# A change to a kernel

A Trainium2 kernel in Tile. Each change is traced through the code before it is run; then its result is given, and at the end why.

## The kernel

This version passes the check below. Parts that the changes do not touch are left out, as marked.

~~~python
from contextlib import ExitStack, contextmanager
import numpy as np
import concourse.bacc as bacc
import concourse.bass as bass
import concourse.tile as tile
from concourse import mybir
from concourse.bass_utils import run_bass_kernel_spmd as run_spmd
F32 = mybir.dt.float32
BF16 = mybir.dt.bfloat16
F32R = mybir.dt.float32r
I32 = mybir.dt.int32
AF = mybir.ActivationFunctionType
ALU = mybir.AluOpType
AX = mybir.AxisListType
P = 128
NB, S, D = 2, 512, 512
NT = NB * S // P
NC = S // P
KD = D // P
# ... lines 20 to 22 left out
NH, HP, NG = 128, 64, 8
# ... lines 24 to 26 left out
AH, AKV, HD = 32, 8, 16
BOT, RDIM, NSLOT, VB = 64, 48, 128, 32
BIG = 1e30
# ... lines 30 to 38 left out
class Kernel:
    def __init__(self, tc, ctx, a, out):
# ... lines 41 to 43 left out
        self.xpool = ctx.enter_context(tc.tile_pool(name="xpool", bufs=1))
        self.dram = ctx.enter_context(
            tc.tile_pool(name="scratch", bufs=1, space=bass.MemoryType.DRAM)
# ... lines 47 to 49 left out
        self.ident = masks[:, 0, :]
        self.upper = masks[:, 1, :]
        self.below = masks[:, 2, :]
# ... lines 53 to 63 left out
    def ssm_const(self):
        with self.tc.tile_pool(name="ssm_const", bufs=1) as pool:
            self.sc = pool
            self.small = pool.tile([P, 80 * 5 + 2 * NPT + KD], F32, name="small")
            self.later = pool.tile([P, S], F32, name="later")
# ... lines 69 to 71 left out
    def weights(self, name, w, w2):
        with (
            self.tc.tile_pool(name=f"w_{name}", bufs=w) as self.wpool,
            self.tc.tile_pool(name=f"w2_{name}", bufs=w2) as self.w2pool,
# ... lines 76 to 78 left out
    def banks(self, name, **tags):
        with ExitStack() as ctx:
            self.psum = {
                tag: ctx.enter_context(
                    self.tc.tile_pool(name=f"{name}_{tag}", bufs=n, space=bass.MemoryType.PSUM)
# ... lines 84 to 87 left out
    def ps(self, tag, shape, name):
        if tag not in self.psum:
            tag = "s"
        return self.psum[tag].tile(shape, F32, tag=tag, name=name)
# ... lines 92 to 99 left out
    def norm_parts(self, tag, each=None, gain=None):
        nc, pool = self.nc, self.npool
        mv = pool.tile([P, NT, 2], F32, tag="mv", name=f"mv_{tag}", bufs=2)
        rstd = pool.tile([P, NT], F32, tag="rstd", name=f"rstd_{tag}", bufs=2)
        hT = [
            self.xpool.tile([P, KD, S], F32, tag=f"hT{b}", name=f"hT{b}_{tag}")
            for b in range(NB)
        ]
        done = {}
        def start(t):
            st = pool.tile([P, 6], F32, tag="bnst", name=f"bnst_{tag}{t}", bufs=3)
            nc.vector.bn_stats(out=st, in_=self.x[t])
            nc.vector.bn_aggr(out=mv[:, t, :], in_=st)
            r = rstd[:, t : t + 1]
            nc.scalar.activation(r, mv[:, t, 1:2], AF.Sqrt, bias=self.eps[:, 0:1])
            nc.vector.reciprocal(r, r)
            h = pool.tile([P, D], F32, tag="h", name=f"h_{tag}{t}", bufs=3)
            nc.vector.tensor_scalar(
                out=h, in0=self.x[t], scalar1=mv[:, t, 0:1], scalar2=r,
                op0=ALU.subtract, op1=ALU.mult,
            )
            done[t] = h if each is None else each(t, h)
        def turn(t):
            h = done.pop(t)
            pt = self.ps("tr", [P, KD, P], f"hps_{tag}{t}")
            for k in range(KD):
                nc.tensor.transpose(pt[:, k, :], h[:, k * P : (k + 1) * P], self.ident)
            c = t % NC
            dst = hT[t // NC][:, :, c * P : (c + 1) * P]
            if gain is None:
                nc.scalar.copy(dst, pt)
            else:
                nc.vector.tensor_tensor(
                    out=dst, in0=pt, in1=gain.unsqueeze(2).to_broadcast([P, KD, P]), op=ALU.mult
                )
        return hT, start, turn
    def norm(self, tag, each=None, gain=None):
        hT, start, turn = self.norm_parts(tag, each, gain)
        for t in range(NT):
            start(t)
            turn(t)
        return hT
# ... lines 142 to 155 left out
    def unpack_in(self, pool, which, ht):
# ... lines 157 to 161 left out
        for half in range(2):
            rows = slice(half * 64, half * 64 + 64)
            nc.sync.dma_start(out=wi[rows], in_=q)
            nc.sync.dma_start(out=sc[rows], in_=s[half].partition_broadcast(64))
        wt = self.wpool.tile([P, KD, P], F32, tag="w", name=f"w{which}_{ht}")
        for half in range(2):
            rows = slice(half * 64, half * 64 + 64)
# ... lines 169 to 171 left out
    def unpack_out(self, pool, ht):
# ... lines 173 to 176 left out
        for qd in range(4):
            rows = slice(qd * 32, qd * 32 + 32)
# ... lines 179 to 185 left out
        wt = self.w2pool.tile([P, D], F32, tag="w2", name=f"w2_{ht}")
        nc.vector.tensor_tensor(out=wt, in0=wi, in1=sc, op=ALU.mult)
        return wt
    def ffn(self, n, then=None):
        tc, nc = self.tc, self.nc
        first = n == 0
# ... lines 192 to 208 left out
        with tc.tile_pool(name=f"ffn{n}", bufs=2) as pool:
            hT = self.norm(f"f{n}")
# ... lines 211 to 231 left out
            with self.in_order():
                parts = then() if then is not None else None
                for t in range(NT):
                    b, c = divmod(t, NC)
                    po = self.ps("mm", [P, D], f"fo{n}_{t}")
                    for ht in range(NHT):
                        nc.tensor.matmul(
                            po, lhsT=act[ht][:, b, c * P : (c + 1) * P], rhs=w2[ht],
                            start=ht == 0, stop=ht == NHT - 1,
                        )
                    nc.vector.scalar_tensor_tensor(
                        out=self.x[t], in0=po, scalar=0.25, in1=self.x[t],
                        op0=ALU.mult, op1=ALU.add,
                    )
                    if parts is not None:
                        hT, start, turn = parts
                        start(t)
                        if t > 0:
                            turn(t - 1)
            return parts
# ... lines 252 to 254 left out
    def ssm(self, hT, start, turn):
        tc, nc = self.tc, self.nc
        self.hT, self.turn = hT, turn
        with ExitStack() as ctx:
            self.sp = ctx.enter_context(tc.tile_pool(name="ssm", bufs=1))
            ctx.enter_context(self.banks("psum_s", tr=1, dd=1, po=4, mm=1, y=1))
            ctx.enter_context(self.in_order())
            self.steps = [
                Step(g, b, q) for g in range(NG) for b in range(NB) for q in range(PAIRS)
# ... lines 264 to 266 left out
            for n in range(len(self.steps) + 2):
                self.period(n)
    def ssm_norm(self):
        nc, small, a = self.nc, self.small, self.a
        nc.sync.dma_start(out=small, in_=a["ssm_small"])
        nc.sync.dma_start(out=self.later, in_=a["later"])
# ... lines 273 to 280 left out
        def each(t, h):
            nc.gpsimd.tensor_tensor(out=self.x[t], in0=self.x[t], in1=h, op=ALU.add)
            sq = self.sc.tile([P, D], F32, tag="sqn", name=f"sqn{t}", bufs=2)
            m = ms[:, t : t + 1]
            nc.scalar.activation(sq, h, AF.Square, accum_out=m)
            nc.scalar.activation(m, m, AF.Sqrt, bias=self.eps[:, 0:1], scale=1.0 / D)
# ... lines 287 to 289 left out
        return self.norm_parts("s", each, small[:, 400 + 2 * NPT :])
    def dt_z(self, b):
        nc, (z, e, o) = self.nc, self.zeo
        bs = slice(b * NC, (b + 1) * NC)
        pz = self.ps("mm" if b else "y", [P, NC, NH], f"pz{b}")
        for c in range(NC):
            for k in range(KD):
                nc.tensor.matmul(
                    pz[:, c, :], lhsT=self.hT[b][:, k, c * P : (c + 1) * P],
                    rhs=self.wdt[:, k, :], start=k == 0, stop=k == KD - 1,
                )
        nc.vector.tensor_tensor(
            out=z[:, bs, :], in0=pz, in1=self.bias[:, 0:1, :].to_broadcast([P, NC, NH]), op=ALU.add
        )
        nc.scalar.activation(e[:, bs, :], z[:, bs, :], AF.Abs)
        nc.scalar.activation(e[:, bs, :], e[:, bs, :], AF.Exp, scale=-1.0)
        nc.vector.tensor_scalar(
            out=o[:, bs, :], in0=e[:, bs, :], scalar1=1.0, scalar2=None, op0=ALU.add
        )
    def dt_log(self, b):
        nc = self.nc
        bs = slice(b * NC, (b + 1) * NC)
        z, e, o = (v[:, bs, :] for v in self.zeo)
        nc.scalar.activation(self.dt[:, bs, :], o, AF.Ln)
    def dt_over(self, b):
        nc = self.nc
        bs = slice(b * NC, (b + 1) * NC)
        z, e, o = (v[:, bs, :] for v in self.zeo)
        nc.vector.scalar_tensor_tensor(
            out=e, in0=o, scalar=-1.0, in1=e, op0=ALU.add, op1=ALU.subtract
        )
        nc.vector.reciprocal(o, o)
    def dt_rest(self, b):
        nc = self.nc
        bs = slice(b * NC, (b + 1) * NC)
# ... lines 325 to 327 left out
        nc.vector.tensor_tensor(out=dt, in0=dt, in1=e, op=ALU.subtract)
        nc.vector.scalar_tensor_tensor(
            out=dt, in0=z, scalar=0.0, in1=dt, op0=ALU.max, op1=ALU.add
# ... lines 331 to 335 left out
    def decay(self, b, name, tag):
        nc = self.nc
        bs = slice(b * NC, (b + 1) * NC)
        m = {"start": self.upper, "dt_end": self.below, "whole": self.ones}[name]
        pd = self.ps(tag, [P, NC, NH], f"pd_{name}{b}")
        nc.tensor.matmul(pd, lhsT=m, rhs=self.zeo[1][:, bs, :], start=True, stop=True)
        d = self.dec[name][:, bs, :]
        nc.scalar.activation(d, pd, AF.Exp)
        if name == "dt_end":
            nc.vector.tensor_tensor(out=d, in0=d, in1=self.dt[:, bs, :], op=ALU.mult)
    def row(self, b, i, tag):
        nc = self.nc
        z, e, o = self.zeo
        v, to = (z, e) if i else (e, o)
        pt = self.ps(tag, [P, NC, P], f"rt{i}_{b}")
        for c in range(NC):
            nc.tensor.transpose(pt[:, c, :], v[:, b * NC + c, :], self.ident)
        to = to[:, b * NC : (b + 1) * NC, :].rearrange("p c t -> p (c t)")
        nc.vector.tensor_copy(to, pt.rearrange("p c t -> p (c t)"))
        nc.sync.dma_start(out=self.rows[b][:, i, :], in_=to)
    def ssm_setup(self):
        nc, sp = self.nc, self.sp
        self.rows = [
            self.dram.tile([NH, 2, S], F32, name=f"rows{b}", tag=f"rows{b}") for b in range(NB)
# ... lines 360 to 366 left out
        nc.scalar.activation(self.bias[:, 1, :], self.bias[:, 1, :], AF.Exp)
        self.dt_z(0)
        self.turn(NT - 1)
        self.dt_z(1)
        for b in range(NB):
# ... lines 372 to 374 left out
        self.group_b(0, 0, late, "po")
        self.group_c(0, 0, late, "po")
# ... lines 377 to 380 left out
        self.decay(0, "start", "po")
        self.row(0, 0, "tr")
        self.decay(0, "whole", "po")
# ... lines 384 to 400 left out
    def project(self, wt, b, name, tag="mm"):
        p = self.ps(tag, [P, S], name)
        for k in range(KD):
            self.nc.tensor.matmul(
                p, lhsT=wt[:, k, :], rhs=self.hT[b][:, k, :], start=k == 0, stop=k == KD - 1
            )
        return p
    def first_tap(self, p, ct, name):
        w = self.convw[:, ct, :]
        acc = self.sp.tile([P, S], F32, tag="acc", name=f"acc_{name}", bufs=2)
        self.nc.scalar.activation(acc, p, AF.Identity, bias=w[:, 4:5], scale=w[:, 3:4])
        return p, w, acc, name
    def conv_taps(self, p, w, acc, name):
        for s in range(1, 4):
            self.nc.vector.scalar_tensor_tensor(
                out=acc[:, s:], in0=p[:, : S - s], scalar=w[:, 3 - s : 4 - s],
                in1=acc[:, s:], op0=ALU.mult, op1=ALU.add,
# ... lines 418 to 421 left out
    def silu(self, out, th, acc):
        self.nc.vector.scalar_tensor_tensor(
            out=out, in0=th, scalar=1.0, in1=acc, op0=ALU.add, op1=ALU.mult
# ... lines 425 to 429 left out
    def group_conv(self, g, b, late, tag, name, ot, ct, bufs):
        sh = self.sh.setdefault((g, b), {})
# ... lines 432 to 434 left out
        def first():
# ... lines 436 to 441 left out
        late.append((first, taps, end))
# ... lines 443 to 446 left out
    def group_bt(self, g, b):
        nc, sh = self.nc, self.sh[g, b]
        pt = self.ps("tr", [P, NC, P], f"bt{g}_{b}")
        for c in range(NC - 1):
            nc.tensor.transpose(pt[:, c, :], sh["BT"][:, c * P : (c + 1) * P], self.ident)
        sh["Btok"] = self.sp.tile([P, NC - 1, P], F32, tag="Btok", name=f"Btok{g}_{b}", bufs=2)
        nc.scalar.copy(sh["Btok"], pt[:, : NC - 1, :])
    def group_cb(self, g, b):
        nc, sh = self.nc, self.sh[g, b]
        pc = self.ps("tr", [P, NC, P], f"cb{g}_{b}")
        for c in range(NC):
            cs = slice(c * P, (c + 1) * P)
# ... lines 459 to 466 left out
    def within(self, cur):
        rows = self.sp.tile([P, 2, 2, S], F32, tag="rows", name=f"rows{cur.n}", bufs=2)
        self.nc.sync.dma_start(
            out=rows, in_=self.rows[cur.b][cur.h0 : cur.h0 + 2].partition_broadcast(P)
        )
        cur.M = []
        for i in range(2):
            m = self.sp.tile([P, S], F32, tag="M", name=f"M{cur.n}_{i}", bufs=4)
            self.nc.vector.tensor_tensor_scan(
                out=m, data0=rows[:, i, 0, :], data1=self.later, initial=0.0,
                op0=ALU.add, op1=ALU.mult,
            )
            cur.M.append(m)
        self.nc.scalar.activation(cur.M[0], cur.M[0], AF.Exp)
        cur.rows = rows
    def times_c(self, cur):
# ... lines 483 to 487 left out
        self.nc.gpsimd.tensor_tensor(
            out=cur.Cs, in0=sh["CT"][:, P:].unsqueeze(1).to_broadcast([P, 2, S - P]),
            in1=cur.rows[:, :, 1, P:], op=ALU.mult,
        )
    def period(self, n):
        nc, sp, a = self.nc, self.sp, self.a
        at = lambda i: self.steps[i] if 0 <= i < len(self.steps) else None
        cur, p1, p2 = at(n), at(n - 1), at(n - 2)
        late = []
        if p1 is not None:
# ... lines 498 to 500 left out
            nc.scalar.activation(v, p1.pg, AF.Tanh, scale=0.5)
            hc = sp.tile([P, NC, P], F32, tag="hc", name=f"hc{p1.n}", bufs=1)
            dt = self.dt[:, b * NC : b * NC + NC, h0 : h0 + 2]
            nc.vector.tensor_tensor(
                out=hc.rearrange(split, h=2), in0=p1.pt.rearrange(split, h=2),
# ... lines 506 to 508 left out
            for c in range(NC - 1):
                for i in range(2):
                    ch = slice(i * HP, (i + 1) * HP)
                    nc.scalar.mul(
                        hd[:, c, ch], p1.pt[:, c, ch],
# ... lines 514 to 516 left out
        if cur is not None:
# ... lines 518 to 523 left out
            if after is not None and q == PAIRS - 3:
                self.group_b(*after, late)
            if after is not None and q == PAIRS - 2:
                self.group_c(*after, late)
            if n == 1:
                self.within(p1)
                nc.scalar.activation(p1.M[1], p1.M[1], AF.Exp)
# ... lines 531 to 534 left out
        if p1 is not None:
            pst = self.ps("tr", [P, NC, P], f"st{p1.n}")
# ... lines 537 to 541 left out
            st = sp.tile([P, NC - 1, P], F32, tag="st", name=f"st{p1.n}", bufs=1)
            nc.scalar.copy(st[:, 0, :], pst[:, 0, :])
            for c in range(1, NC - 1):
                for i in range(2):
                    ch = slice(i * HP, (i + 1) * HP)
                    h = p1.h0 + i
                    nc.vector.scalar_tensor_tensor(
                        out=st[:, c, ch], in0=st[:, c - 1, ch],
                        scalar=self.dec["whole"][:, p1.b * NC + c, h : h + 1],
                        in1=pst[:, c, ch], op0=ALU.mult, op1=ALU.add,
                    )
        for one in late:
            one[0]()
        if p2 is not None:
            if p2.q == 0:
                self.po = [self.ps("po", [P, D], f"po{p2.n}_{c}") for c in range(NC)]
            for c in range(NC):
                nc.tensor.matmul(
                    self.po[c], lhsT=p2.yg[:, c * P : (c + 1) * P], rhs=self.wo[p2.ct],
                    start=p2.q == 0, stop=p2.q == PAIRS - 1,
                )
            if p2.q == PAIRS - 1:
# ... lines 564 to 570 left out
                nc.scalar.activation(
                    r, pr, AF.Sqrt, bias=self.eps[:, 1:2], scale=1.0 / (PAIRS * P)
                )
                nc.vector.reciprocal(r, r)
        if cur is not None and after is not None:
# ... lines 576 to 579 left out
        if cur is not None:
            if n > 0:
                nc.scalar.activation(cur.M[1], cur.M[1], AF.Exp)
            th = self.conv_taps(*conv)
            for one in late:
                one[1]()
# ... lines 586 to 589 left out
        if p2 is not None and p2.q == PAIRS - 1:
            for half in range(2):
                add = sp.tile([P, 2, D], F32, tag="ez"[half], name=f"add{p2.n}_{half}", bufs=1)
                for i in range(2):
                    c = 2 * half + i
                    nc.scalar.mul(add[:, i, :], self.po[c], r[:, c : c + 1])
                    x = self.x[p2.b * NC + c]
                    nc.gpsimd.tensor_tensor(out=x, in0=x, in1=add[:, i, :], op=ALU.add)
        if p1 is not None:
            py = self.ps("y", [P, S], f"py{p1.n}")
            for c in range(NC):
                cs = slice(c * P, (c + 1) * P)
                for i in range(2):
                    ch = slice(i * HP, (i + 1) * HP)
                    nc.tensor.matmul(
                        py[ch, cs], lhsT=hc[:, c, ch],
                        rhs=p1.M[i].rearrange("p (c t) -> p c t", c=NC)[:, c, :],
                        start=c == 0, stop=c == 0, skip_group_check=True,
                    )
            for c in range(1, NC):
                cs = slice(c * P, (c + 1) * P)
                for i in range(2):
                    ch = slice(i * HP, (i + 1) * HP)
                    nc.tensor.matmul(
                        py[ch, cs], lhsT=st[:, c - 1, ch],
                        rhs=p1.Cs[:, i, cs.start - P : cs.stop - P],
                        start=False, stop=True, skip_group_check=True,
                    )
            p1.yg = sp.tile([P, S], F32, tag="yg", name=f"yg{p1.n}", bufs=2)
            nc.vector.scalar_tensor_tensor(
                out=p1.yg, in0=p1.hid, scalar=self.skip[:, p1.ct : p1.ct + 1], in1=py,
                op0=ALU.mult, op1=ALU.add,
# ... lines 622 to 626 left out
            else:
                sq = sp.tile([P, S], F32, tag="sq", name=f"sq{p1.n}", bufs=1)
                nc.scalar.activation(sq, p1.yg, AF.Square)
                nc.gpsimd.tensor_tensor(out=self.ssum, in0=self.ssum, in1=sq, op=ALU.add)
            p1.ssum = self.ssum
            if p1.b == 0:
                wt = self.w2(a["w_out"][p1.ct], f"wo{p1.ct}")
                nc.scalar.mul(wt, wt, self.gnorm[:, p1.ct : p1.ct + 1])
                self.wo[p1.ct] = wt
        for one in late:
            one[2]()
        self.setup_later(n)
        if cur is not None:
# ... lines 640 to 643 left out
            cur.pt = self.ps("tr", [P, NC, P], f"ht{cur.n}")
            for c in range(NC):
                nc.tensor.transpose(
                    cur.pt[:, c, :], cur.hid[:, c * P : (c + 1) * P], self.ident
                )
    def memory_setup(self, pool):
        nc, a = self.nc, self.a
        m = self.m = {}
        for name, shape in (
            ("m_wq", [P, KD, BOT]), ("m_wr", [BOT, RDIM]), ("m_keys", [BOT, NSLOT]),
            ("m_vals", [P, KD, NSLOT]), ("m_wvd", [P, KD, VB]), ("m_wvu", [VB, D]),
            ("m_wu1", [P, KD, P]), ("m_cols", [P, 2]),
        ):
            m[name] = pool.tile(shape, F32, name=name)
# ... lines 658 to 668 left out
        nc.scalar.copy(m["rk"], p[:RDIM, :NSLOT])
# ... lines 670 to 676 left out
        nc.scalar.copy(vd, p[:VB, :NSLOT])
        p = self.ps("tr", [P, D], "p_vu")
        nc.tensor.matmul(p, lhsT=vd, rhs=m["m_wvu"], start=True, stop=True)
        m["slots"] = pool.tile([P, D], F32, name="m_slots")
        nc.scalar.copy(m["slots"], p)
    def memory(self, n):
        nc, m = self.nc, self.m
        with self.tc.tile_pool(name=f"mem{n}", bufs=1) as pool:
            mv2 = pool.tile([P, NT, 2], F32, name=f"mv2_{n}")
            def each(t, h):
                st = pool.tile([P, 6], F32, tag="bn2", name=f"bn2_{n}{t}", bufs=3)
                nc.vector.bn_stats(out=st, in_=h)
                nc.vector.bn_aggr(out=mv2[:, t, :], in_=st)
                nc.vector.scalar_tensor_tensor(
                    out=self.x[t], in0=h, scalar=0.5, in1=self.x[t], op0=ALU.mult, op1=ALU.add
                )
                return h
            hT = self.norm(f"m{n}", each)
# ... lines 695 to 697 left out
            nc.vector.tensor_reduce(out=tot, in_=lv, axis=AX.X, op=ALU.add)
            pt = self.ps("tr", [P, 1], f"ptot{n}")
            nc.tensor.matmul(pt, lhsT=self.ones, rhs=tot, start=True, stop=True)
            nc.vector.tensor_scalar(
                out=tot, in0=pt, scalar1=1.0 / (NB * S), scalar2=1e-6, op0=ALU.mult, op1=ALU.add
# ... lines 703 to 711 left out
            for b in range(NB):
                pz = self.ps("mm", [P, S], f"pz{n}_{b}")
                for k in range(KD):
                    nc.tensor.matmul(
                        pz, lhsT=m["m_wu1"][:, k, :], rhs=hT[b][:, k, :],
# ... lines 717 to 722 left out
                nc.vector.tensor_scalar(
                    out=th, in0=th, scalar1=0.044715, scalar2=1.0, op0=ALU.mult, op1=ALU.add
                )
                nc.vector.tensor_tensor(out=th, in0=th, in1=z, op=ALU.mult)
                nc.scalar.activation(th, th, AF.Tanh, scale=float(np.sqrt(2.0 / np.pi)))
                nc.vector.scalar_tensor_tensor(
                    out=th, in0=th, scalar=1.0, in1=z, op0=ALU.add, op1=ALU.mult
# ... lines 730 to 736 left out
                pq = self.ps("mm", [P, S], f"pq{n}_{b}")
                for k in range(KD):
                    nc.tensor.matmul(
                        pq[:BOT], lhsT=m["m_wq"][:, k, :], rhs=hT[b][:, k, :],
# ... lines 741 to 743 left out
                nc.scalar.copy(q, pq[:BOT])
# ... lines 745 to 747 left out
                nc.scalar.copy(rq, pr[:RDIM])
                pw = self.ps("tr", [P, NC, P], f"pw{n}_{b}")
                for c in range(NC):
                    t = b * NC + c
                    cs = slice(c * P, (c + 1) * P)
# ... lines 753 to 757 left out
                    sc, at = (
                        pool.tile([P, NSLOT], F32, tag=f"{x}", name=f"{x}{n}_{t}", bufs=2)
                        for x in ("sc", "at")
                    )
                    for i, (dst, size) in enumerate(((sc, RDIM), (at, BOT))):
                        nc.vector.scalar_tensor_tensor(
                            out=dst, in0=ps[:, i, :], scalar=1.0 / float(np.sqrt(size)),
                            in1=m["rel"], op0=ALU.mult, op1=ALU.add,
                        )
                    top = pool.tile([P, 8], F32, tag="top", name=f"top{n}_{t}", bufs=2)
                    rest = pool.tile([P, NSLOT], F32, tag="rest", name=f"rest{n}_{t}", bufs=2)
                    nc.vector.max(out=top, in_=sc)
                    nc.vector.match_replace(
                        out=rest, in_to_replace=top, in_values=sc, imm_value=-3e38
                    )
                    nc.vector.tensor_tensor(out=rest, in0=rest, in1=sc, op=ALU.is_equal)
                    nc.vector.scalar_tensor_tensor(
                        out=at, in0=rest, scalar=-BIG, in1=at, op0=ALU.mult, op1=ALU.add
                    )
                    nc.vector.tensor_reduce(
                        out=top[:, 0:1], in_=at, axis=AX.X, op=ALU.max, negate=True
                    )
                    nc.scalar.activation(
                        at, at, AF.Exp, bias=top[:, 0:1], accum_out=sums[:, t : t + 1]
                    )
                    nc.tensor.transpose(pw[:, c, :], at, self.ident)
                w = pool.tile([P, NC, P], F32, tag="wT", name=f"wT{n}_{b}", bufs=2)
                nc.scalar.copy(w, pw)
                wT.append(w)
            g = pool.tile([P, NT], F32, name=f"gate{n}")
            nc.scalar.activation(g, learned, AF.Tanh, bias=m["sc"][:, 0:1], scale=0.25)
            nc.vector.tensor_scalar(
                out=g, in0=g, scalar1=1.0, scalar2=1.25, op0=ALU.add, op1=ALU.mult
            )
            nc.vector.tensor_tensor(out=g, in0=g, in1=u, op=ALU.add)
            for one, two, op0, op1 in (
                (0.0, 5.0, ALU.max, ALU.min),
                (0.5, 1.0 / 1.5, ALU.subtract, ALU.mult),
                (0.0, 1.0, ALU.max, ALU.min),
            ):
                nc.vector.tensor_scalar(
                    out=g, in0=g, scalar1=one, scalar2=two, op0=op0, op1=op1
                )
            nc.scalar.activation(
                g, g, AF.Tanh, bias=m["sc"][:, 2:3], scale=m["sc"][:, 1:2]
            )
            nc.vector.tensor_scalar(
                out=g, in0=g, scalar1=1.0, scalar2=0.5, op0=ALU.add, op1=ALU.mult
            )
            nc.vector.scalar_tensor_tensor(
                out=g, in0=g, scalar=0.05, in1=g, op0=ALU.is_ge, op1=ALU.mult
            )
            nc.vector.reciprocal(sums, sums)
            nc.vector.scalar_tensor_tensor(
                out=g, in0=g, scalar=0.5, in1=sums, op0=ALU.mult, op1=ALU.mult
            )
            for t in range(NT):
                b, c = divmod(t, NC)
                po = self.ps("mm", [P, D], f"pmo{n}_{t}")
                nc.tensor.matmul(po, lhsT=wT[b][:, c, :], rhs=m["slots"], start=True, stop=True)
                nc.vector.scalar_tensor_tensor(
                    out=self.x[t], in0=po, scalar=g[:, t : t + 1], in1=self.x[t],
                    op0=ALU.mult, op1=ALU.add,
                )
    def attention(self):
        nc, a = self.nc, self.a
        with self.tc.tile_pool(name="attn", bufs=1) as pool:
            self.ap = pool
            self.rope = pool.tile([P, 4, S], F32, name="rope")
# ... lines 827 to 837 stand in the diff
            self.ws = [self.w(a["a_wqk"][t], f"a_wqk{t}") for t in range(5)]
# ... lines 839 to 845 stand in the diff
                for t in range(2)
            ]
            self.V = [pool.tile([P, NC, AKV, 32], F32, name=f"V{b}") for b in range(NB)]
            for v in self.V:
                nc.gpsimd.memset(v, 0.0)
                nc.gpsimd.memset(v[:, :, :, HD : HD + 1], 1.0)
            self.tops = [pool.tile([P, 4, 32], F32, name=f"top{i}") for i in range(NC)]
            for top in self.tops:
# ... lines 854 to 972 stand in the diff
                    pv[:, c], lhsT=self.hT[b][:, k, c * P : (c + 1) * P], rhs=self.wv[:, k, :],
# ... lines 974 to 1049 stand in the diff
        nc = self.nc
        pt = self.ps("s", [P, NC, 4, 32], f"po{b}_{t}")
        for c in range(NC):
            nc.tensor.transpose(
# ... lines 1054 to 1059 stand in the diff
            out=self.O[b][:, :, t, :].rearrange("p c (s d) -> p c s d", d=HD),
# ... lines 1061 to 1083 stand in the diff
        for t in range(NT):
            self.nc.sync.dma_start(out=self.out[t * P : (t + 1) * P, :], in_=self.x[t])
def body(tc, a, out):
    with ExitStack() as ctx:
        k = Kernel(tc, ctx, a, out)
        four = {"tr": 2, "mm": 2, "dd": 2, "y": 2}
        with k.ssm_const(), k.weights("a", 20, 12):
            with k.banks("psum_a", **four):
                parts = k.ffn(0, k.ssm_norm)
            k.ssm(*parts)
            with k.banks("psum_d", **four):
                k.ffn(1)
        with k.banks("psum_e", **four):
            k.memory_setup(ctx.enter_context(tc.tile_pool(name="memory", bufs=1)))
            k.memory(0)
        with k.banks("psum_b", pq=2, mx=2, av=1, s=1), k.weights("b", 6, 4):
            k.attention()
        with k.banks("psum_c", **four):
            k.memory(1)
        k.store()
def masks():
    i = np.arange(P)
    m = np.zeros((P, 4, P), np.float32)
    m[:, 0] = i[:, None] == i[None]
    m[:, 1] = i[:, None] <= i[None]
    m[:, 2] = i[:, None] > i[None]
    m[:, 3] = 1
    return m
def spreads():
    m = np.zeros((P, 7, P), np.float32)
    for s in range(0, P, HD):
        for d in range(HD // 2):
            m[s + d + HD // 2, 0, s + d] = -1
            m[s + d, 0, s + d + HD // 2] = 1
    for half in range(2):
        for s in range(4):
            for d in range(HD):
                i, o = 64 * half + HD * s + d, 32 * s + d
                m[i, 1 + 2 * half, o] = m[i, 2 + 2 * half, o + HD] = 1
                m[i, 5 + half, o] = m[i, 5 + half, o + HD] = 1
    return m
def picks():
    m = np.zeros((4, 32, 8, P), np.float32)
    for t in range(8):
        m[:, t, t] = 1
    return m.reshape(P, 8, P)
def rope():
    freq = np.float32(1.0) / np.float32(10000.0) ** (
        np.arange(0, HD, 2, dtype=np.float32) / np.float32(HD)
    )
    ang = np.outer(freq, np.arange(S, dtype=np.float32))
    head = np.stack([np.tile(f(ang), (2, 1)) for f in (np.cos, np.sin)], axis=1)
    head = np.concatenate([head * np.float32(0.25), head], axis=1)
    return np.tile(head, (P // HD, 1, 1)).astype(np.float32)
def w_tiles(w):
    o, i = w.shape
    return w.reshape(o // P, P, i // P, P).transpose(0, 3, 2, 1)
def pad_hidden(v, axis):
    to = [(0, 0)] * v.ndim
    to[axis] = (0, NHT * P - HID)
    return np.pad(v, to)
def layout(v):
    a = {"x": v["L0_attn_x"].reshape(NB * S, D), "masks": masks()}
    later = np.arange(P)[:, None] < np.arange(P)[None]
    a["later"] = np.tile(later, (1, NC)).astype(np.float32)
    for n in (1, 3):
        w = pad_hidden(v[f"L0_ffn_w{n}"].reshape(HID, KD, 64), 0)
        s = pad_hidden(v[f"L0_ffn_s{n}"].reshape(HID, KD, 2), 0)
# ... lines 1152 to 1154 left out
    w = pad_hidden(np.concatenate([w, w], axis=1).reshape(D, HID).T, 0)
    a["q2"] = w.reshape(NHT, P, D)
    s = np.repeat(v["L0_ffn_s2"], 2).reshape(D, HID // 32).T
    s = np.pad(s, ((0, NHT * 4 - HID // 32), (0, 0)))
    a["s2"] = s.reshape(NHT, 4, D)
    a["w_in"] = w_tiles(v["L0_attn_in_proj_w"])
    a["w_out"] = v["L0_attn_out_proj_w"].T.reshape(NPT, P, D)
# ... lines 1162 to 1171 left out
    def rows_in(w):
        return w.T.reshape(-1, P, w.shape[0]).transpose(1, 0, 2)
# ... lines 1174 to 1186 left out
    q = v["L1_attn_Wq"].reshape(AH, HD, D)[order].reshape(AH * HD, D)
# ... lines 1188 to 1191 left out
    a["a_future"][:, S - P :] = np.where(i[:, None] < i[None], -BIG, 0)
    a["a_wv"] = w_tiles(v["L1_attn_Wv"])[0]
    a["a_wo"] = v["L1_attn_Wo"].T.reshape(AH, HD, D)[order].reshape(KD, P, D)
    a["rope"] = rope()
    a["ssm_rows"] = np.stack([v["L0_attn_dt_bias"], v["L0_attn_A_log"]])
    return a
def kernel(**inputs):
# ... lines 1199 to 1201 left out
    for name, v in arrays.items():
        v = np.ascontiguousarray(v)
        given[f"in_{name}_dram"] = v
        aps[name] = nc.dram_tensor(
            f"in_{name}_dram", v.shape, mybir.dt.from_np(v.dtype), kind="ExternalInput"
        ).ap()
    out = nc.dram_tensor("out_0_dram", (NB * S, D), F32, kind="ExternalOutput").ap()
# ... lines 1209 to 1211 left out
    return r.results[0]["out_0_dram"].reshape(NB, S, D)
~~~

## The check

Each version is built for the chip and then run in the instruction-level simulator with its race detector on. The run must end, and the outputs must be finite and agree with the reference within bounds. A version can fail by a data race, a semaphore race, a deadlock, NaN or inf, wrong values, a read of memory that it has not written, or a refusal by the build. The simulator fills memory that was never written with NaN and refuses most reads of bytes that still belong to an earlier tile. Tile gives a tile its slot at its first write; tiles of one tag take their slots in the order in which the code first writes them, while other ready work may be reordered; a deadlock over slots is found when the kernel is built.

## Change 1, to the kernel above

~~~diff
--- before.py
+++ after.py
@@ -827,11 +827,6 @@
             nc.sync.dma_start(out=self.rope, in_=a["rope"])
             self.future = pool.tile([P, S], F32, name="future")
             nc.sync.dma_start(out=self.future, in_=a["a_future"])
-            self.mask = pool.tile([P, 2, P], BF16, name="mask")
-            nc.vector.tensor_copy(self.mask[:, 0, :], self.ident)
-            nc.vector.tensor_scalar(
-                out=self.mask[:, 1, :], in0=self.below, scalar1=-BIG, scalar2=None, op0=ALU.mult
-            )
             self.spread = pool.tile([P, 7, P], F32R, name="spread")
             self.pick = pool.tile([P, 8, P], F32R, name="pick")
             self.wv = self.w(a["a_wv"], "a_wv")
@@ -839,7 +834,7 @@
             nc.gpsimd.dma_start(out=self.spread, in_=a["a_spread"])
             nc.gpsimd.dma_start(out=self.pick, in_=a["a_pick"])
             self.awo = [self.w2(a["a_wo"][k], f"a_wo{k}") for k in range(KD)]
-            self.hT = self.norm("a")
+            self.hT, *norm = self.norm_parts("a")
             self.q2 = [pool.tile([P, NB, S], F32R, name=f"q2_{t}") for t in range(8)]
             self.k2 = [
                 [pool.tile([P, NB, S], F32R, name=f"k2_{t}{i}") for i in range(2)]
@@ -854,119 +849,145 @@
                 nc.gpsimd.memset(top, 0.0)
             self.mT, self.O = {}, {}
             with self.in_order():
-                self.attend()
-    def attend(self):
-        halves = [(b, half) for b in range(NB) for half in range(2)]
-        units = [
-            (b, 4 * half + t, i, x)
-            for b, half in halves for t in range(4) for i in range(NC) for x in range(2)
-        ]
-        def ahead(n):
-            for _ in range(min(n, len(units))):
-                b, t, i, x = one = units.pop(0)
-                self.maxima(*one)
-                if t % 4 == 3 and i == NC - 1 and x == 1:
-                    self.turn_maxima(b, t // 4)
-        steps = [(b, u) for b in range(NB) for u in (4, 0, 1, 2, 3)]
-        for n in range(len(steps) + 2):
-            self.project_step(steps, n)
-            if n >= 3:
-                ahead(4)
-        for b in range(NB):
-            self.O[b] = self.xpool.tile(
-                [P, NC, 8, 4 * HD], F32, tag=f"hT{b}", name=f"O{b}"
-            )
-        hs = [(b, t, j, x) for b in range(NB) for t in range(8) for j in range(NC) for x in range(2)]
-        later = []
-        for n in range(len(hs) + 2):
-            now, later = later, []
-            if n >= 2:
-                b, t, j, x = hs[n - 2]
-                self.weigh(b, t, j, x)
-                if (j, x) == (NC - 1, 1):
-                    later.append(lambda b=b, t=t: self.normalise(b, t))
-            if n < len(hs):
-                self.weights_of(*hs[n])
-            for one in now:
-                one()
-            ahead(1)
-            if n < len(hs) and hs[n][:2] == (1, 1):
-                _, _, j, x = hs[n]
-                (self.out_product if x else self.out_turn)(0, j, "s")
-        self.normalise(*hs[-1][:2]) if later else None
-        for c in range(NC + 1):
-            if c < NC:
-                self.out_turn(1, c, "s")
-            if c > 0:
-                self.out_product(1, c - 1, "mx")
+                self.attend(*norm)
+    def attend(self, start, turn):
+        for t in range(NC):
+            start(t)
+            turn(t)
+        tiles = [(b, t) for b in range(NB) for t in range(8)]
+        maxima = [[(3, 0, 2)], [(0, 0, 4)]], [[(3, 2, 2)], [(1, 0, 4)]], [[(2, 0, 2)], [(2, 2, 2)]]
+        def measure(b, t, j, when):
+            for i, s, n in maxima[j][when] if j < 3 else ():
+                self.maxima(b, t, i, s, n)
+            if (j, when) == (3, 0) and t % 2:
+                self.turn_maxima(b, t // 2)
+        self.st, self.wt, self.oT = {}, {}, {}
+        first = [(0, u) for u in (4, 0, 1, 2, 3)] + [(1, 4)]
+        ahead = [(0, t, j, when) for t in range(2) for j in range(4) for when in range(2)]
+        for n in range(len(first) + 2):
+            for m, part in ((n, self.qk), (n - 1, self.rotate), (n - 2, self.spread_out)):
+                if 0 <= m < len(first):
+                    part(*first[m])
+                if n > 3:
+                    for one in ahead[:2 if m == n else 1]:
+                        measure(*one)
+                    del ahead[:2 if m == n else 1]
+            if n < NC:
+                start(NC + n)
+                turn(NC + n)
+            if n == 1:
+                self.project_values(0)
+        for one in ahead:
+            measure(*one)
+        jobs = {}
+        def job(at, t, j, f, *args):
+            jobs.setdefault((at, t, j), []).append((f, args))
+        for t, u in ((0, 0), (2, 1), (4, 2), (6, 3)):
+            job(0, t, 2, self.qk, 1, u, 0)
+            job(0, t, 3, self.qk, 1, u, 1)
+            job(0, t + 1, 0, self.rotate, 1, u)
+            job(0, t + 1, 2, self.spread_out, 1, u)
+        job(0, 5, 3, self.project_values, 1)
+        for c in range(NC):
+            job(1, c, 2, self.out_turn, 0, c, 0, KD)
+            job(1, c, 3, self.out_product, 0, c, 0, KD)
+        for c in range(NC):
+            t, j = divmod(4 * 6 + 2 + c, 4)
+            job(1, t, j, self.out_turn, 1, c, 0, KD - 1)
+            t, j = divmod(4 * 6 + 3 + c, 4)
+            job(1, t, j, self.out_product, 1, c, 0, KD - 1)
+        steps = [(b, t, j) for b, t in tiles for j in range(NC)]
+        for n in range(len(steps)):
+            b, t, j = steps[n]
+            to = tiles[n // NC + 2] if n // NC + 2 < len(tiles) else None
+            self.weights_of(b, t, j)
+            if to:
+                measure(*to, j, 0)
+            if n:
+                self.weigh(*steps[n - 1])
+            if j == 1 and n > NC:
+                self.normalise(*tiles[n // NC - 1])
+            if to:
+                measure(*to, j, 1)
+            for f, args in jobs.get(steps[n], ()):
+                f(*args)
+        self.weigh(*steps[-1])
+        self.normalise(*tiles[-1])
+        for c in range(NC):
+            self.out_turn(1, c, KD - 1, KD)
+        for c in range(NC):
+            self.out_product(1, c, KD - 1, KD)
     def parts(self, hi, lo, x):
         self.nc.scalar.copy(hi, x)
         self.nc.vector.tensor_tensor(out=lo, in0=x, in1=hi, op=ALU.subtract)
-    def project_step(self, steps, n):
+    def qk(self, b, u, half=None):
         nc, pool = self.nc, self.ap
-        tile = lambda tag, name, bufs, dt=F32R: pool.tile([P, S], dt, tag=tag, name=name, bufs=bufs)
-        if n == 0:
-            self.st = {}
-        if n < len(steps):
-            b, u = steps[n]
-            p = self.ps("pq", [P, 2, S], f"pqk{u}_{b}")
-            for k in range(KD):
-                nc.tensor.matmul(
-                    p[:, 0, :], lhsT=self.ws[u][:, k, :], rhs=self.hT[b][:, k, :],
-                    start=k == 0, stop=k == KD - 1,
-                )
-            self.st[n] = {"p": p}
-        if 0 <= n - 1 < len(steps):
-            b, u = steps[n - 1]
-            st = self.st[n - 1]
-            for i, x in enumerate(st["parts"]):
-                nc.tensor.matmul(
-                    st["p"][:, 1, :], lhsT=self.spread[:, 0, :], rhs=x, start=i == 0, stop=i == 1
-                )
-            f = 0 if u < 4 else 2
-            r = pool.tile([P, 2, S], F32, tag="w", name=f"r{u}_{b}", bufs=3)
-            for i in range(2):
-                nc.vector.tensor_tensor(
-                    out=r[:, i, :], in0=st["p"][:, i, :], in1=self.rope[:, f + i, :], op=ALU.mult
-                )
-            nc.gpsimd.tensor_tensor(out=r[:, 0, :], in0=r[:, 0, :], in1=r[:, 1, :], op=ALU.add)
-        if 0 <= n - 2 < len(steps):
-            b, u = steps[n - 2]
-            parts = self.st.pop(n - 2)["rparts"]
-            for half in range(2):
-                if u == 4:
-                    for i, x in enumerate(parts):
-                        pd = self.ps("mx" if half else ("av", "s")[i], [P, S], f"pd{u}_{b}_{half}{i}")
-                        nc.tensor.matmul(
-                            pd, lhsT=self.spread[:, 5 + half, :], rhs=x, start=True, stop=True
-                        )
-                        (nc.scalar.copy if i else nc.vector.tensor_copy)(
-                            self.k2[half][i][:, b, :], pd
-                        )
-                else:
-                    pd = self.ps(("av", "s")[half], [P, S], f"pd{u}_{b}_{half}")
-                    for i, x in enumerate(parts):
-                        nc.tensor.matmul(
-                            pd, lhsT=self.spread[:, 1 + 2 * half + i, :], rhs=x,
-                            start=i == 0, stop=i == 1,
-                        )
-                    nc.scalar.copy(self.q2[2 * u + half][:, b, :], pd)
-        if n < len(steps):
-            b, u = steps[n]
-            hi, lo = (tile(x, f"{x}{u}_{b}", 2) for x in ("hi", "lo"))
-            self.parts(hi, lo, p[:, 0, :])
-            self.st[n]["parts"] = hi, lo
-            if u == 0:
-                self.project_values(b)
-        if 0 <= n - 1 < len(steps):
-            b, u = steps[n - 1]
-            hi, lo = (tile("r" + x, f"r{x}{u}_{b}", 2) for x in ("hi", "lo"))
-            nc.scalar.copy(hi, r[:, 0, :])
-            nc.gpsimd.tensor_tensor(out=lo, in0=r[:, 0, :], in1=hi, op=ALU.subtract)
-            self.st[n - 1]["rparts"] = hi, lo
+        if not half:
+            shape, tag = ([P, 2, S], "pq") if half is None else ([P, S], "s")
+            p = self.ps(tag, shape, f"pqk{u}_{b}")
+            self.st[b, u] = {"two": p} if half is None else {"p": p}
+        st = self.st[b, u]
+        if half is None:
+            st["p"] = st["two"][:, 0, :]
+        ks = range(KD) if half is None else range(2 * half, 2 * half + 2)
+        for k in ks:
+            nc.tensor.matmul(
+                st["p"], lhsT=self.ws[u][:, k, :], rhs=self.hT[b][:, k, :],
+                start=k == 0, stop=k == KD - 1,
+            )
+        if half == 0:
+            return
+        hi, lo = (
+            pool.tile([P, S], F32R, tag=x, name=f"{x}{u}_{b}", bufs=2) for x in ("hi", "lo")
+        )
+        self.parts(hi, lo, st["p"])
+        f = 0 if u < 4 else 2
+        r = pool.tile([P, 2, S], F32, tag="r2", name=f"r{u}_{b}", bufs=2)
+        nc.vector.tensor_tensor(
+            out=r[:, 0, :], in0=st["p"], in1=self.rope[:, f, :], op=ALU.mult
+        )
+        st["parts"], st["r"] = (hi, lo), r
+    def rotate(self, b, u):
+        nc, pool = self.nc, self.ap
+        st = self.st[b, u]
+        p = st["two"][:, 1, :] if "two" in st else self.ps("s", [P, S], f"prot{u}_{b}")
+        for i, x in enumerate(st["parts"]):
+            nc.tensor.matmul(p, lhsT=self.spread[:, 0, :], rhs=x, start=i == 0, stop=i == 1)
+        f = 0 if u < 4 else 2
+        r = st["r"]
+        nc.vector.tensor_tensor(out=r[:, 1, :], in0=p, in1=self.rope[:, f + 1, :], op=ALU.mult)
+        nc.gpsimd.tensor_tensor(out=r[:, 0, :], in0=r[:, 0, :], in1=r[:, 1, :], op=ALU.add)
+        hi, lo = (
+            pool.tile([P, S], F32R, tag="r" + x, name=f"r{x}{u}_{b}", bufs=2)
+            for x in ("hi", "lo")
+        )
+        nc.scalar.copy(hi, r[:, 0, :])
+        nc.gpsimd.tensor_tensor(out=lo, in0=r[:, 0, :], in1=hi, op=ALU.subtract)
+        st["rparts"] = hi, lo
+    def spread_out(self, b, u):
+        nc = self.nc
+        parts = self.st.pop((b, u))["rparts"]
+        for half in range(2):
+            if u == 4:
+                for i, x in enumerate(parts):
+                    pd = self.ps("mx", [P, S], f"pd{u}_{b}_{half}{i}")
+                    nc.tensor.matmul(
+                        pd, lhsT=self.spread[:, 5 + half, :], rhs=x, start=True, stop=True
+                    )
+                    (nc.scalar.copy if i else nc.vector.tensor_copy)(
+                        self.k2[half][i][:, b, :], pd
+                    )
+            else:
+                pd = self.ps("mx", [P, S], f"pd{u}_{b}_{half}")
+                for i, x in enumerate(parts):
+                    nc.tensor.matmul(
+                        pd, lhsT=self.spread[:, 1 + 2 * half + i, :], rhs=x,
+                        start=i == 0, stop=i == 1,
+                    )
+                nc.scalar.copy(self.q2[2 * u + half][:, b, :], pd)
     def project_values(self, b):
         nc = self.nc
-        pv = self.ps("mx", [P, NC, AKV, HD], f"pv{b}")
+        pv = self.ps("s", [P, NC, AKV, HD], f"pv{b}")
         for c in range(NC):
             for k in range(KD):
                 nc.tensor.matmul(
@@ -974,76 +995,73 @@
                     start=k == 0, stop=k == KD - 1,
                 )
         nc.scalar.copy(self.V[b][:, :, :, :HD], pv)
-    def maxima(self, b, t, i, x):
+    def maxima(self, b, t, i, first, n):
         nc = self.nc
         nk = (i + 1) * P
-        ps = [self.ps("mx", [P, S], f"s{b}_{t}_{i}_{x}{y}") for y in range(2)]
+        ps = [self.ps("mx", [P, S], f"s{b}_{t}_{i}_{first}{y}") for y in range(2)]
+        at = [ps[y % 2][:, y // 2 * nk : (y // 2 + 1) * nk] for y in range(n)]
         for j in range(2):
-            for y in range(2):
-                rows = slice(64 * x + 32 * y, 64 * x + 32 * y + 32)
+            for y in range(n):
+                rows = slice(32 * (first + y), 32 * (first + y) + 32)
                 nc.tensor.matmul(
-                    ps[y][:, :nk], lhsT=self.q2[t][rows, b, i * P : nk],
-                    rhs=self.k2[t // 4][j][rows, b, :nk], start=j == 0, stop=j == 1,
-                )
-        for y in range(2):
-            s = 2 * x + y
+                    at[y], lhsT=self.q2[t][rows, b, i * P : nk],
+                    rhs=self.k2[t // 4][j][rows, b, :nk],
+                    start=j == 0 and y < 2, stop=j == 1 and y >= n - 2, skip_group_check=True,
+                )
+        for y in range(n):
+            s = first + y
             junk = self.ap.tile([P, S], F32, tag="junk", name=f"j{b}_{t}_{i}_{s}", bufs=2)
             nc.vector.tensor_tensor_reduce(
-                out=junk[:, :nk], in0=ps[y][:, :nk], in1=self.future[:, S - nk :], scale=1.0,
+                out=junk[:, :nk], in0=at[y], in1=self.future[:, S - nk :], scale=1.0,
                 scalar=-3e38, op0=ALU.add, op1=ALU.max, accum_out=self.tops[i][:, s, t : t + 1],
             )
-    def turn_maxima(self, b, half):
-        nc = self.nc
-        pt = self.ps("s", [P, NC, P], f"pm{b}_{half}")
+    def turn_maxima(self, b, u):
+        nc = self.nc
+        pt = self.ps("s", [P, NC, P], f"pm{b}_{u}")
         for i, top in enumerate(self.tops):
             nc.tensor.transpose(pt[:, i, :], top.rearrange("p s r -> p (s r)"), self.ident)
-        mT = self.mT[b, half] = self.ap.tile(
-            [P, S], F32R, tag="mT", name=f"mT{b}_{half}", bufs=2
-        )
+        mT = self.mT[b, u] = self.ap.tile([P, S], F32R, tag="mT", name=f"mT{b}_{u}", bufs=2)
         nc.vector.tensor_scalar(
             out=mT, in0=pt.rearrange("p c t -> p (c t)"), scalar1=-1.0, scalar2=None, op0=ALU.mult
         )
-    def weights_of(self, b, t, j, x):
+    def weights_of(self, b, t, j):
         nc = self.nc
         nq = S - j * P
         ks = slice(j * P, (j + 1) * P)
-        ps = self.ps("pq", [P, 2, S], f"w{b}_{t}_{j}_{x}")
-        for y in range(2):
-            nc.tensor.matmul(
-                ps[:, y, :P], lhsT=self.mask[:, 0, :], rhs=self.mask[:, 1, :],
-                start=True, stop=False, skip_group_check=True,
-            )
+        ps = [self.ps("pq", [P, 2, S], f"w{b}_{t}_{j}_{x}") for x in range(2)]
         for z in range(3):
-            for y in range(2):
-                rows = slice(64 * x + 32 * y, 64 * x + 32 * y + 32)
+            for s in range(4):
+                rows = slice(32 * s, 32 * s + 32)
                 l = self.pick[rows, t, :] if z == 2 else self.k2[t // 4][z][rows, b, ks]
                 r = (
-                    self.mT[b, t // 4][rows, j * P :]
+                    self.mT[b, t // 2][rows, j * P :]
                     if z == 2
                     else self.q2[t][rows, b, j * P :]
                 )
                 nc.tensor.matmul(
-                    ps[:, y, :nq], lhsT=l, rhs=r, start=False, stop=z == 2, skip_group_check=True
-                )
-        self.wt = getattr(self, "wt", {})
-        w = self.wt[b, t, j, x] = self.ap.tile(
-            [P, 2, S], F32, tag="w", name=f"w{b}_{t}_{j}_{x}", bufs=3
-        )
-        nc.scalar.activation(w[:, :, :nq], ps[:, :, :nq], AF.Exp)
-    def weigh(self, b, t, j, x):
-        nc = self.nc
-        if (j, x) == (0, 0):
+                    ps[s // 2][:, s % 2, :nq], lhsT=l, rhs=r, start=z == 0, stop=z == 2,
+                    skip_group_check=True,
+                )
+        w = self.wt[b, t, j] = self.ap.tile([P, 4, S], F32, tag="w", name=f"w{b}_{t}_{j}", bufs=2)
+        for x in range(2):
+            nc.scalar.activation(w[:, 2 * x : 2 * x + 2, :nq], ps[x][:, :, :nq], AF.Exp)
+        nc.gpsimd.affine_select(
+            out=w[:, :, :P], in_=w[:, :, :P], pattern=[[0, 4], [1, P]], compare_op=ALU.is_ge,
+            fill=0.0, base=0, channel_multiplier=-1,
+        )
+    def weigh(self, b, t, j):
+        nc = self.nc
+        if j == 0:
             self.av = self.ps("av", [P, S], f"av{b}_{t}")
-        w = self.wt.pop((b, t, j, x))
+        w = self.wt.pop((b, t, j))
         nq = S - j * P
-        for y in range(2):
-            s = 2 * x + y
+        for s in range(4):
             nc.tensor.matmul(
                 self.av[32 * s : 32 * s + 32, j * P :],
-                lhsT=self.V[b][:, j, t // 4 * 4 + s, :], rhs=w[:, y, :nq],
+                lhsT=self.V[b][:, j, t // 4 * 4 + s, :], rhs=w[:, s, :nq],
                 start=j == 0, stop=j == NC - 1,
             )
-        if (j, x) == (NC - 1, 1):
+        if j == NC - 1:
             self.oraw = self.ap.tile([P, S], F32, tag="oraw", name=f"oraw{b}_{t}", bufs=2)
             nc.scalar.copy(self.oraw, self.av)
     def normalise(self, b, t):
@@ -1054,6 +1072,8 @@
                 pt[:, c, :, :].rearrange("p s d -> p (s d)"), self.oraw[:, c * P : (c + 1) * P],
                 self.ident,
             )
+        if b not in self.O:
+            self.O[b] = self.xpool.tile([P, NC, 8, 4 * HD], F32, tag=f"hT{b}", name=f"O{b}")
         r = self.ap.tile([P, NC, 4], F32, tag="r", name=f"r{b}_{t}", bufs=2)
         nc.vector.reciprocal(r, pt[:, :, :, HD])
         nc.vector.tensor_tensor(
@@ -1061,23 +1081,22 @@
             in0=pt[:, :, :, :HD],
             in1=r.unsqueeze(3).to_broadcast([P, NC, 4, HD]), op=ALU.mult,
         )
-    def out_turn(self, b, c, tag):
+    def out_turn(self, b, c, k0, k1):
         nc = self.nc
         o = self.O[b][:, c].rearrange("p t d -> p (t d)")
-        pt = self.ps(tag, [P, KD, P], f"pot{b}_{c}")
-        for k in range(KD):
+        pt = self.ps("s", [P, KD, P], f"pot{b}_{c}_{k0}")
+        for k in range(k0, k1):
             nc.tensor.transpose(pt[:, k, :], o[:, k * P : (k + 1) * P], self.ident)
-        self.oT = getattr(self, "oT", {})
-        oT = self.oT[b, c] = self.ap.tile([P, KD, P], F32, tag="oT", name=f"oT{b}_{c}", bufs=2)
-        nc.scalar.copy(oT, pt)
-    def out_product(self, b, c, tag):
+        oT = self.oT[b, c] = self.ap.tile(
+            [P, KD, P], F32, tag="oT", name=f"oT{b}_{c}_{k0}", bufs=4
+        )
+        nc.scalar.copy(oT[:, k0:k1, :], pt[:, k0:k1, :])
+    def out_product(self, b, c, k0, k1):
         nc = self.nc
         oT = self.oT.pop((b, c))
-        po = self.ps(tag, [P, D], f"pao{b}_{c}")
-        for k in range(KD):
-            nc.tensor.matmul(
-                po, lhsT=oT[:, k, :], rhs=self.awo[k], start=k == 0, stop=k == KD - 1
-            )
+        po = self.ps("mx", [P, D], f"pao{b}_{c}_{k0}")
+        for k in range(k0, k1):
+            nc.tensor.matmul(po, lhsT=oT[:, k, :], rhs=self.awo[k], start=k == k0, stop=k == k1 - 1)
         xt = self.x[b * NC + c]
         nc.vector.tensor_tensor(out=xt, in0=po, in1=xt, op=ALU.add)
     def store(self):
~~~

### Trace

1. Hunks in order.
- `self.mask` removed (BF16 tile, two vector writes).
- `norm` becomes `norm_parts("a")`; `start` and `turn` move into `attend`.
- `attend` rewritten: new order; `O[b]` no longer allocated here.
- `project_step` split into `qk`, `rotate`, `spread_out`: PSUM tags pq, s, mx; new SBUF tag r2.
- `project_values`: tag mx to s.
- `maxima`: up to four row tiles over two mx banks.
- `turn_maxima`: once per two tiles, key `t // 2`.
- `weights_of`: both pq slots, `w` [P,4,S] bufs=2, mask by `affine_select` after Exp.
- `weigh`: four heads per call.
- `normalise`: allocates `O[b]` on tag `hT{b}`.
- `out_turn`, `out_product`: k ranges, oT bufs=4.

2. Pools: `pq=2, mx=2, av=1, s=1`; pq tiles are two banks, total 4+2+1+1 = 8. `norm_parts.turn` asks for "tr", which `ps` maps to "s". SBUF per partition: w 12 to 16 KiB, r2 adds 8, oT 4 to 8, mask frees 0.5. The total cannot be formed, since the sizes of `x` and the constants are left out.

3. Prologue order, `first` = (0,4),(0,0),(0,1),(0,2),(0,3),(1,4). Trip n runs `qk` n, `rotate` n-1, `spread_out` n-2. The pq tile of `qk` n is released after `rotate` n in trip n+1, so two slots suffice. r2, hi, lo, rhi, rlo each live one trip with bufs=2. `hT[1]` is turned in trips 0 to 3 and first read by `qk(1,4)` in trip 5. k2 for b=0 is written in trip 2, q2[0..1] in trip 3, and `measure` begins at `n > 3`. Four items go per trip over trips 4 to 7: 16, the whole of `ahead`. The last but one is (0,1,3,0), giving `mT[0,0]`.

4. Are tops columns complete? The `maxima` table covers (i=3: s 0-1, 2-3), (i=0: 0-3), (i=1: 0-3), (i=2: 0-1, 2-3). `turn_maxima(b, t//2)` comes at j=3 of odd t, after both columns. Tile index m measures tile m+2, so `mT[0,1]` is written in step (0,1,3) while `mT[0,0]` is read: two live, bufs=2. `mT[0,2]` arrives at (0,3,3), after the last reader of `mT[0,0]`. `pick[rows, t]` takes row t, which holds column t. Stale columns are finite through the memset and are multiplied by 0.

5. q2 for b=1: `spread_out(1,0)` at (0,1,2); first measure of (1,0) at (0,6,0). `spread_out(1,3)` at (0,7,2) writes q2[6..7], measured at (1,4). `V[1]` is written at (0,5,3), read at (1,0). All writers come first.

6. Does the single s slot deadlock? `qk(1,u,0)` takes it at (0,t,2) and releases it after half 1 at the end of (0,t,3), t even. Between them: `normalise` only at j=1, `turn_maxima` only for odd `to` tile, and t+2 is even. The two mx tiles in `measure` free after their reduces. At (0,5,3): `turn_maxima`, then `project_values`, each self-contained. No s user sits inside the held span.

7. Does `O[b]` wait on `hT{b}`? `O[0]` is first written at (0,1,1); the last reader of `hT[0]` is `qk(0,3)` in trip 4. `O[1]` is first written at (1,1,1); last reader of `hT[1]` is `qk(1,3,1)` at (0,6,3). Both slots are free in time.

8. Output stage. b=0: `out_turn(0,c)` at (1,c,2), after `normalise(0,7)` at (1,0,1). b=1: `divmod(26+c,4)` gives (6,2),(6,3),(7,0),(7,1); k 0..2 reads columns 0..383, tiles t=0..5, and `normalise(1,5)` ran at (1,6,1). Products follow one step later and pop `oT[1,c]` under distinct keys. The tail turns k=3 four times into four oT slots after `normalise(1,7)`. Only `k0:k1` is copied and read; the two partial products add into `xt`. `oraw` of tile m is set in `weigh` at step (m+1,0) and read at (m+1,1).

9. Exp before the mask. The old code put -BIG into future positions of the diagonal block before Exp. Now `w[:, :, :P]` holds exp(score - causal max) for future keys too. For query 0 the max is one score, so the exponent can be positive; it overflows only above about 88. q carries the factor 0.25 from `rope`, inputs are normalised, head size is 16. The weight scale is left out. For ordinary scales the difference is well below 88. `affine_select` keeps where column - partition >= 0, query >= key, filling 0: the same set as `below` (partition > column masked). It runs on GpSimd on SBUF only, which is legal.

10. `weights_of` banks: s maps to `ps[s // 2][:, s % 2]`, four row tiles in four different banks, each 512 fp32. `start=z == 0` clears each bank once, z=1,2 accumulate. Exp reads `:nq`, exactly what was written. w bufs=2: `w` of step n is written while step n-1 awaits `weigh`; step n-2 is already weighed. pq frees after Exp. `weigh` keeps its column tiles and `start=j == 0` per quadrant.

11. `maxima` flags with n=4: `at[0]`, `at[2]` in `ps[0]`, `at[1]`, `at[3]` in `ps[1]`. i=1: nk=256, columns 0..255 and 256..511, inside the bank. `start` only on y<2 at j=0 clears the bank; y=2,3 find bits clear and overwrite; j=1 accumulates. The Trainium skill, "PSUM — Partial Sum Buffer", gives this idiom for disjoint columns, so the sums are right as far as flags go.

12. Are two row tiles writing one bank? With `first=0, n=4`, y=0 uses rows 0..31 and y=2 uses rows 64..95, K=32 each: different row tiles. Both write `ps[0]`, all 128 partitions, so the same bank and quadrants. TensorE sequence: y0 (bank A, row 0), y1 (bank B, row 32), y2 (bank A, row 64), y3 (bank B, row 96), then again for j=1. The same PSUM page states that different row tiles cannot access one bank at the same time, that software must synchronise them, and that the collision was measured. The Trainium skill, "TensorE: Matmul & The Clock Gate", states that matmuls on distinct row groups run concurrently, starting about 4 ns apart, so y2 overlaps y0. Tile gives two TensorE instructions queue order only, and y2 has no data dependence on y0, the columns being disjoint. No printed line puts a wait between them; `skip_group_check=True` concerns accumulation groups. The body of `in_order` is left out. The old code had `ps[y]` per row tile, one bank each. This is an unordered pair on one bank.

13. It is first met in trip 4 of the prologue: `ahead[1]` = (0,0,0,1) calls `maxima(0,0,0,0,4)`, before any `weights_of`.

14. Weighing. The bank conflict of step 12 is present on every schedule and comes before the possible overflow of step 9. The SBUF growth of about 16 KiB would fail earlier, at build, but cannot be summed. Slots, writers and flags close in steps 3 to 11. Forecast: a PSUM bank conflict in `maxima` with n=4.

Verdict before the run: it fails with a data race (chance of passing: 30 in 100).

### Result

The version failed with a data race.

~~~text
PsumBankConflict: PSUM bank conflict (core 0): PE WRITE(s0_0_0_00_14986) and the earlier PE WRITE(s0_0_0_00_14986) both use PSUM bank 4, partitions 0-31, and nothing orders them: the earlier instruction is PE instruction #5390 and engine PE is only synchronized with PE instructions through #5389. PSUM collision: two Tensor Engine matmuls from different row tiles (stationary operands at SBUF partitions 0 and 64, tiling mode 32x128) write the same PSUM bank quadrant (partitions 0-127 and 0-127) without ordering. The PE array runs different row tiles of one tiling mode concurrently; on trn2 this is NRT error 1004 (PSUM_COLLISION) at 4 or more fp32 columns per matmul and silently wrong sums at 1-2 columns.
Prior Instruction I-14988 :  PE Matmult wait:S[DVE_49]>=2900 out=[dt.float32@s0_0_0_00_14986_set:[[512, 128], [1, 128]]] in=[dt.float32r@k2_00_14735_set:[[1024, 32], [1, 128]], dt.float32r@q2_0_14727_set:[[1024, 32], [1, 128]]] start_tensor_calc=True stop_tensor_calc=False tile_size=(32, 128) tile_position=(0, 0) 
Current Instruction I-14990 :  PE Matmult out=[dt.float32@s0_0_0_00_14986_set+128:[[512, 128], [1, 128]]] in=[dt.float32r@k2_00_14735_set+65536:[[1024, 32], [1, 128]], dt.float32r@q2_0_14727_set+65536:[[1024, 32], [1, 128]]] start_tensor_calc=False stop_tensor_calc=False tile_size=(32, 128) tile_position=(64, 0) 
~~~

## Trying a fix

Step 12 found this: I-14988 and I-14990 are `y=0` and `y=2` at `j=0`, tile positions (0, 0) and (64, 0), both writing `ps[0]`, PSUM bank 4. Two-head calls give each row tile its own bank; the reduces separate successive users of a slot.

~~~diff
--- before.py
+++ after.py
@@ -856,5 +856,9 @@
             turn(t)
         tiles = [(b, t) for b in range(NB) for t in range(8)]
-        maxima = [[(3, 0, 2)], [(0, 0, 4)]], [[(3, 2, 2)], [(1, 0, 4)]], [[(2, 0, 2)], [(2, 2, 2)]]
+        maxima = (
+            [[(3, 0, 2)], [(0, 0, 2), (0, 2, 2)]],
+            [[(3, 2, 2)], [(1, 0, 2), (1, 2, 2)]],
+            [[(2, 0, 2)], [(2, 2, 2)]],
+        )
         def measure(b, t, j, when):
             for i, s, n in maxima[j][when] if j < 3 else ():
~~~

Both n=4 entries, for i=0 and i=1, become pairs with n=2, so no tile of `maxima` takes two row tiles. The second call waits for the first call's reduces to free the two mx slots, in program order, without a cycle. Every `tops` column is still written. No space is added. What remains is a hidden later fault, chiefly in `affine_select` after Exp, where an overflowed value would be replaced by zero; a pass is likely. Chance of passing: 82 in 100.

The patched version produced NaN or inf.

~~~text
NonfiniteError: dt.float32@w0_0_0_0_15214_set:[[1024, 128], [1, 1024]]_acted has 23 nonfinite elements, 0.017547607421875%
~~~

### A second try, on top of the first

The bank conflict is gone and a fault that it hid now shows: step 9's overflow. `w0_0_0_0` is the first PSUM tile of step (0,0,0), its 1024 columns being two heads of 512. After `AF.Exp` 23 of 131072 elements, 0.0175%, are nonfinite. `mT` holds the negated maximum over causal keys only, so a future key's exponent may be far above zero; past about 88 Exp gives inf, likely here. The change dropped the -BIG matmul from before Exp; `affine_select` zeroes these places only afterwards, too late for the Exp output. Future keys lie only in the first `P` columns. A cap at 30 there, before Exp, keeps `affine_select`. Causal exponents are at most about zero, so the cap leaves them alone. `maxima` already adds `future` before its maximum.

~~~diff
--- before.py
+++ after.py
@@ -1049,4 +1049,7 @@
         w = self.wt[b, t, j] = self.ap.tile([P, 4, S], F32, tag="w", name=f"w{b}_{t}_{j}", bufs=2)
         for x in range(2):
+            nc.vector.tensor_scalar(
+                out=ps[x][:, :, :P], in0=ps[x][:, :, :P], scalar1=30.0, scalar2=None, op0=ALU.min
+            )
             nc.scalar.activation(w[:, 2 * x : 2 * x + 2, :nq], ps[x][:, :, :nq], AF.Exp)
         nc.gpsimd.affine_select(
~~~

The largest Exp in the diagonal block becomes exp(30), about 1e13, which is finite, and `affine_select` then writes 0 over it. Later columns hold past keys only. The cap is an fp32 VectorE write to PSUM, ordered by Tile after the matmuls and before Exp, with no new tile or space. A later fault in the order of slots or in the output stage may still be hidden, but steps 3 to 11 closed those points. Chance of passing: 85 in 100.

The patched version passed the check.

The runs confirm both causes: with two-head calls the conflict is gone, and with the cap Exp stays finite. The patched version was not run on a chip. The first try held a pass likely, since `affine_select` would replace an overflowed value by zero; the check stopped earlier, at Exp's output. The places that the cap changes are future keys in the first `P` columns, and `affine_select` then fills those with 0, so the cap may change no output and only keep Exp finite for the check. No run shows inf reaching an output. The two patches together remove the bank conflict and the nonfinite values, giving up four heads per `maxima` call and adding two VectorE writes per step.

## Why change 1 failed

The Trainium skill, "PSUM — Partial Sum Buffer", gives the deciding rule: different row tiles of one tiling mode may not write one bank × quadrant unsynchronised, even at disjoint columns. The earlier `ps[y][:, :nk]` gave each row tile its own bank.

The second rule: a mask after Exp does not keep Exp finite when the subtracted maximum excludes masked keys. Formerly -BIG entered before Exp.

A chip would be harmed by the bank conflict (not run): at 128 columns per matmul, above the threshold of 4, the message gives error 1004.

The trace in hindsight. Steps 12 and 13 decided the first fault, and both hold.

The result settles the space doubt of steps 2 and 14, since the build went through. It also settles that `in_order`, left out in step 12, puts no wait between these two matmuls.

Step 9 named the threshold of the second fault but guessed at the weight scale: "well below 88" does not hold for these inputs, since Exp gave nonfinite values once the bank conflict was gone. Step 14 rightly placed the conflict ahead of it.

To carry over. When a change packs several small-K matmul outputs into one PSUM bank, list for each bank the start partition of the operands of every matmul that writes it. Disjoint columns and correct `start` flags do not make two row tiles of one tiling mode safe in one bank × quadrant when no wait or explicit drain separates their writes. When a mask moves behind Exp, bound the masked exponents first.
